# A change to a kernel

A Trainium2 kernel in Tile for eight cores. Each change is traced through the code before it is run; then its result is given, and at the end why.

## The reference

~~~python
import numpy as np
import jax
import jax.numpy as jnp
def _softmax(x, axis=-1):
    return jax.nn.softmax(x, axis=axis)
def _gelu(x):
    return jax.nn.gelu(x, approximate=True)
def _silu(x):
    return jax.nn.silu(x)
def _sigmoid(x):
    return jax.nn.sigmoid(x)
def _layernorm(x, axis=-1, eps=1e-05):
    m = jnp.mean(x, axis=axis, keepdims=True)
    v = jnp.var(x, axis=axis, keepdims=True)
    return (x - m) / jnp.sqrt(v + eps)
def _scatter_add(tgt, idx, src, axis=0):
    return tgt.at[idx].add(src)
def _segment_sum(src, seg, n):
    return jax.ops.segment_sum(src, seg, n)
kernel_name = 'mk_xattn_ffn_d1_seqx_r8_776fa1'
def setup_float32(seed: int=0):
    np.random.seed(seed)
    _w = jnp.asarray
    def _rec_inputs():
        import jax
        import jax.numpy as jnp
        _rk = jax.random.key(0)
        x = 7.22e-05 + 1 * jax.random.normal(jax.random.fold_in(_rk, 1), (16, 128, 256), jnp.float32)
        _lenS = 128 - jax.random.randint(jax.random.fold_in(_rk, 7), (16,), 0, max(1, 128 // 4) + 1, jnp.int32)
        _lenS2 = 128 - jax.random.randint(jax.random.fold_in(_rk, 8), (16,), 0, max(1, 128 // 4) + 1, jnp.int32)
        _ctx_512P = jax.random.normal(jax.random.fold_in(_rk, 11), (16, 16, 64), jnp.float32)
        _ctx_512c = jax.random.dirichlet(jax.random.fold_in(_rk, 511), 0.3 * jnp.ones((16,), jnp.float32), (16, 128))
        _ctx_512t = jnp.einsum('bsk,bkd->bsd', _ctx_512c, _ctx_512P)
        _ctx_512t = _ctx_512t * jax.lax.rsqrt(jnp.mean(jnp.square(_ctx_512t)) + 1e-12) * 0.953939
        ctx_512 = -0.000514642 + 1.00011 * (_ctx_512t + 0.3 * jax.random.normal(jax.random.fold_in(_rk, 611), (16, 128, 64), jnp.float32))
        return (x, ctx_512)
    x, ctx_512 = _rec_inputs()
    def _L0_xattn_setup():
        import jax, jax.numpy as jnp
        import numpy as np
        import math
        NUM_Q_HEADS = 32
        NUM_KV_HEADS = 8
        key = jax.random.key(0)
        k1, k2, k3 = jax.random.split(key, 3)
        B, S, E = (2, 256, 256)
        kv_E = NUM_KV_HEADS * (E // NUM_Q_HEADS)
        q = jax.random.normal(k1, (B, S, E), dtype=jnp.float32)
        k = jax.random.normal(k2, (B, S, kv_E), dtype=jnp.float32)
        v = jax.random.normal(k3, (B, S, kv_E), dtype=jnp.float32)
        return {'q': q, 'k': k, 'v': v}
    _L0_xattn_all = _L0_xattn_setup()
    _L0_xattn_in = {k: v for k, v in _L0_xattn_all.items() if k in ()}
    del _L0_xattn_all
    def _L0_ffn_setup():
        import jax, jax.numpy as jnp
        import numpy as np
        NUM_ACT = 2
        key = jax.random.key(0)
        k1, k2, k3, k4, k5 = jax.random.split(key, 5)
        B, S, D, I, E = (4, 64, 256, 512, 8)
        x = jax.random.normal(k1, (B, S, D), dtype=jnp.float32)
        gate_w = jax.random.normal(k2, (E, D), dtype=jnp.float32) * 0.02
        w1 = jax.random.normal(k3, (E, I, D), dtype=jnp.float32) * 0.02
        w2 = jax.random.normal(k4, (E, D, I), dtype=jnp.float32) * 0.02
        w3 = jax.random.normal(k5, (E, I, D), dtype=jnp.float32) * 0.02
        return {'x': x, 'gate_w': gate_w, 'w1': w1, 'w2': w2, 'w3': w3}
    _L0_ffn_all = _L0_ffn_setup()
    _L0_ffn_in = {k: v for k, v in _L0_ffn_all.items() if k in ('gate_w', 'w1', 'w2', 'w3')}
    del _L0_ffn_all
    return {'x': x, 'ctx_512': ctx_512, 'L0_ffn_gate_w': _L0_ffn_in['gate_w'], 'L0_ffn_w1': _L0_ffn_in['w1'], 'L0_ffn_w2': _L0_ffn_in['w2'], 'L0_ffn_w3': _L0_ffn_in['w3']}
def reference_float32(x, ctx_512, L0_ffn_gate_w, L0_ffn_w1, L0_ffn_w2, L0_ffn_w3):
    import jax
    import jax.numpy as jnp
    def _L0_xattn_ref(q, k, v):
        import jax, jax.numpy as jnp
        import numpy as np
        import math
        NUM_Q_HEADS = 32
        NUM_KV_HEADS = 8
        B, S, E = q.shape
        H, KV = (NUM_Q_HEADS, NUM_KV_HEADS)
        D = E // H
        G = H // KV
        scale = math.sqrt(D)
        qh = q.reshape(B, S, KV, G, D).transpose(0, 2, 3, 1, 4)
        kh = k.reshape(B, S, KV, D).transpose(0, 2, 1, 3)
        vh = v.reshape(B, S, KV, D).transpose(0, 2, 1, 3)
        scores = jnp.einsum('bkgsd,bktd->bkgst', qh, kh) / scale
        weights = jax.nn.softmax(scores, axis=-1)
        out = jnp.einsum('bkgst,bktd->bkgsd', weights, vh)
        return out.transpose(0, 3, 1, 2, 4).reshape(B, S, E)
    def _L0_ffn_ref(x, gate_w, w1, w2, w3):
        import jax, jax.numpy as jnp
        import numpy as np
        NUM_ACT = 2
        B, S, D = x.shape
        xt = x.reshape(-1, D)
        scores = jnp.einsum('ti,ei->te', xt, gate_w)
        probs = jax.nn.softmax(scores, axis=-1)
        expert_weights, expert_indices = jax.lax.top_k(probs, NUM_ACT)
        expert_weights = expert_weights / expert_weights.sum(axis=-1, keepdims=True)
        x1 = jax.nn.silu(jnp.einsum('ti,eoi->teo', xt, w1))
        x3 = jnp.einsum('ti,eoi->teo', xt, w3)
        expert_outs_all = jnp.einsum('teo,eio->tei', x1 * x3, w2)
        sel = jnp.take_along_axis(expert_outs_all, expert_indices[:, :, None], axis=1)
        out = jnp.einsum('tai,ta->ti', sel, expert_weights)
        return out.reshape(B, S, D)
    x = x + _L0_xattn_ref(_layernorm(x, axis=-1), ctx_512, ctx_512)
    x = x + _L0_ffn_ref(_layernorm(x, axis=-1), L0_ffn_gate_w, L0_ffn_w1, L0_ffn_w2, L0_ffn_w3)
    return x
_drawn_inputs = setup_float32
def setup_float32(seed=0):
    import zlib
    import numpy as np
    out = dict(_drawn_inputs(seed))
    spreads = {}
    factors = {'L0_ffn_gate_w': 5.254, 'L0_ffn_w1': 4.615, 'L0_ffn_w2': 4.568, 'L0_ffn_w3': 4.567}
    for name, (base, spread) in spreads.items():
        noise = np.random.default_rng([zlib.crc32(name.encode()), seed]).standard_normal(out[name].shape)
        drawn = base * np.exp(spread * noise) if base else spread * noise
        out[name] = jnp.asarray(drawn.astype(out[name].dtype))
    for name, factor in factors.items():
        out[name] = (out[name] * factor).astype(out[name].dtype)
    return out
def setup_inputs():
    return {k: jnp.asarray(v).astype(jnp.bfloat16) for k, v in setup_float32(0).items()}
def reference(**inputs):
    out = reference_float32(**{k: v.astype(jnp.float32) for k, v in inputs.items()})
    return jax.tree.map(lambda v: v.astype(jnp.bfloat16), out)
~~~

## The kernel

This version passes the check below.

~~~python
from contextlib import ExitStack
import numpy as np
import ml_dtypes
from concourse import bass, mybir
AF = mybir.ActivationFunctionType
OP = mybir.AluOpType
AX = mybir.AxisListType
F32 = mybir.dt.float32
F16 = mybir.dt.float16
I32 = mybir.dt.int32
BF = mybir.dt.bfloat16
PSUM = bass.MemoryType.PSUM
R8 = ("core_a", "core_b", "hbm")
SCALE = float(1.0 / np.sqrt(8.0))
K2MAX = 198.0
def input_shard_spec():
    return {
        "x": (R8, None, None),
        "ctx_512": (R8, None, None),
        "L0_ffn_w1": (R8, None, None),
        "L0_ffn_w2": (R8, None, None),
        "L0_ffn_w3": (R8, None, None),
    }
def slow_path(tc, S):
    nc = tc.nc
    V, A, T, G = nc.vector, nc.scalar, nc.tensor, nc.gpsimd
    xs, cs, idf, gT, wall = S["xs"], S["cs"], S["idf"], S["gT"], S["wall"]
    with tc.tile_pool(name="sl", bufs=1) as sl, tc.tile_pool(name="sps", bufs=1, space=PSUM) as sp:
        q = sl.tile([128, 2, 256], F32, name="sq")
        kf = sl.tile([128, 2, 64], F32, name="skf")
        o = sl.tile([128, 2, 256], F32, name="so")
        mv = sl.tile([128, 2, 2], F32, name="smv")
        st = sl.tile([128, 6], F32, name="sst")
        r = sl.tile([128, 2], F32, name="sr")
        x1 = sl.tile([128, 2, 256], F32, name="sx1")
        xT = sl.tile([128, 2, 2, 128], BF, name="sxT")
        xT32 = sl.tile([128, 2, 2, 128], F32, name="sxT32")
        gt = sl.tile([128, 2, 8], F32, name="sgt")
        def ln(dst, src):
            for b in range(2):
                V.bn_stats(st[:], src[:, b, :])
                V.bn_aggr(mv[:, b, :], st[:])
            V.tensor_scalar(r[:], mv[:, :, 1], 1e-5, None, OP.add)
            for b in range(2):
                G.tensor_tensor(r[:, b:b + 1], r[:, b:b + 1], S["mh"], OP.pow)
            for b in range(2):
                V.tensor_scalar(dst[:, b, :], src[:, b, :], mv[:, b, 0:1], r[:, b:b + 1], OP.subtract, OP.mult)
        ln(q, xs)
        V.tensor_copy(kf[:], cs[:])
        qt = sl.tile([8, 5, 128], F32, name="sqt")
        mx = sl.tile([128, 4], F32, name="smx")
        pe = sl.tile([128, 4, 128], F32, name="spe")
        pt = sl.tile([128, 4, 128], F32, name="spt")
        sm = sl.tile([128, 4], F32, name="ssm")
        xk = sl.tile([128, 40], F32, name="sxk")
        ov = sl.tile([128, 32], F32, name="sov")
        ps5 = sp.tile([8, 4, 128], F32, name="sps5")
        ps6 = sp.tile([8, 128], F32, name="sps6")
        pss = sp.tile([128, 4, 128], F32, name="spss")
        pso = sp.tile([128, 4, 8], F32, name="spso")
        for b in range(2):
            with tc.For_i(0, 8, 1) as kh:
                V.tensor_copy(xk[:, 0:32], q[:, b, bass.ds(kh * 32, 32)])
                V.tensor_copy(xk[:, 32:40], kf[:, b, bass.ds(kh * 8, 8)])
                for g in range(4):
                    T.transpose(ps5[:, g, :], xk[:, g * 8:g * 8 + 8], idf)
                T.transpose(ps6[:], xk[:, 32:40], idf)
                V.tensor_copy(qt[:, 0:4, :], ps5[:])
                V.tensor_copy(qt[:, 4, :], ps6[:])
                for g in range(4):
                    T.matmul(pss[:, g, :], qt[:, g, :], qt[:, 4, :], start=True, stop=True)
                V.reduce_max(mx[:], pss[:], axis=AX.X)
                V.tensor_tensor(pe[:], pss[:], mx[:].unsqueeze(2).to_broadcast([128, 4, 128]), OP.subtract)
                A.activation(pe[:], pe[:], AF.Exp, scale=SCALE)
                V.reduce_sum(sm[:], pe[:], axis=AX.X)
                V.reciprocal(sm[:], sm[:])
                for g in range(4):
                    T.transpose(pss[:, g, :], pe[:, g, :], idf)
                V.tensor_copy(pt[:], pss[:])
                for g in range(4):
                    T.matmul(pso[:, g, :], pt[:, g, :], xk[:, 32:40], start=True, stop=True)
                V.tensor_tensor(ov[:].rearrange("p (g d) -> p g d", d=8), pso[:],
                                sm[:].unsqueeze(2).to_broadcast([128, 4, 8]), OP.mult)
                V.tensor_copy(o[:, b, bass.ds(kh * 32, 32)], ov[:])
        V.tensor_tensor(x1[:], o[:], xs[:], OP.add)
        ln(q, x1)
        tp = sp.tile([128, 2, 128], F32, name="stp")
        lg = sp.tile([128, 8], F32, name="slg")
        m8 = sl.tile([128, 8], F32, name="sm8")
        ex = sl.tile([128, 8], F32, name="sex")
        dn = sl.tile([128, 1], F32, name="sdn")
        for b in range(2):
            for k in range(2):
                T.transpose(tp[:, k, :], q[:, b, k * 128:(k + 1) * 128], idf)
            V.tensor_copy(xT32[:, :, b, :], tp[:])
            V.tensor_copy(xT[:, :, b, :], tp[:])
            for k in range(2):
                T.matmul(lg[:], xT32[:, k, b, :], gT[:, k, :], start=(k == 0), stop=(k == 1))
            V.max(m8[:], lg[:])
            V.tensor_scalar(ex[:], lg[:], m8[:, 0:1], None, OP.subtract)
            A.activation(ex[:], ex[:], AF.Exp)
            V.scalar_tensor_tensor(gt[:, b, :], lg[:], m8[:, 1:2], ex[:], OP.is_ge, OP.mult)
            V.reduce_sum(dn[:], gt[:, b, :], axis=AX.X)
            V.reciprocal(dn[:], dn[:])
            V.tensor_scalar(gt[:, b, :], gt[:, b, :], dn[:], None, OP.mult)
        we = sl.tile([128, 4, 768], BF, name="swe")
        ge = sl.tile([128, 2], F32, name="sge")
        s1 = sl.tile([128, 256], BF, name="ss1")
        hT = sl.tile([128, 4, 256], BF, name="shT")
        h13 = sp.tile([128, 2, 256], F32, name="sh13")
        yp = sp.tile([128, 2, 256], F32, name="syp")
        with tc.For_i(0, 8, 1) as e:
            for c in range(4):
                V.tensor_copy(we[:, c, :], wall[c][:, bass.ds(e, 1), :].rearrange("p o f -> p (o f)"))
            V.tensor_copy(ge[:], gt[:, :, bass.ds(e, 1)].rearrange("p b o -> p (b o)"))
            for c in range(4):
                for j in range(2):
                    for k in range(2):
                        T.matmul(h13[:, j, :], we[:, c, (j * 2 + k) * 128:(j * 2 + k + 1) * 128],
                                 xT[:, k].rearrange("p b t -> p (b t)"), start=(k == 0), stop=(k == 1))
                A.activation(s1[:], h13[:, 0, :], AF.Silu)
                V.tensor_tensor(hT[:, c, :], h13[:, 1, :], s1[:], OP.mult)
            for b in range(2):
                for c in range(4):
                    T.matmul(yp[:, b, :], hT[:, c, b * 128:(b + 1) * 128], we[:, c, 512:768], start=(c == 0), stop=(c == 3))
                V.scalar_tensor_tensor(x1[:, b, :], yp[:, b, :], ge[:, b:b + 1], x1[:, b, :], OP.mult, OP.add)
        for b in range(2):
            V.tensor_copy(S["ob"][b][:], x1[:, b, :])
def kernel(tc, ins, outs):
    nc = tc.nc
    x, ctx, gate = ins["x"], ins["ctx_512"], ins["L0_ffn_gate_w"]
    w1, w2, w3 = ins["L0_ffn_w1"], ins["L0_ffn_w2"], ins["L0_ffn_w3"]
    out = outs[0]
    V, A, T, G = nc.vector, nc.scalar, nc.tensor, nc.gpsimd
    ET = mybir.EngineType
    eye = np.eye(128, dtype=np.float32)
    up = np.triu(np.ones((128, 128), np.float32))
    one = np.ones((128, 128), np.float32)
    iot = np.tile(np.arange(1, 129, dtype=np.float32)[None], (128, 1))
    gm = np.zeros((128, 4), np.float32)
    for p in range(128):
        gm[p, (p // 8) % 4] = 1.0
    ca_d = nc.inline_tensor(eye.astype(np.float16), name="c_a")
    cs_d = nc.inline_tensor(np.concatenate([gm, np.full((128, 1), -0.5, np.float32), np.full((128, 1), np.e, np.float32), eye[:, 0:8]], 1).copy(), name="c_s")
    cb_d = nc.inline_tensor(np.concatenate([eye, up, one, iot], 1).astype(ml_dtypes.bfloat16), name="c_b")
    cf_d = nc.inline_tensor(eye.copy(), name="c_f")
    with tc.tile_pool(name="sb", bufs=1) as sb, tc.tile_pool(name="wk", bufs=2) as wk:
        cs = sb.tile([128, 2, 64], BF, name="cs")
        xs = sb.tile([128, 2, 256], BF, name="xs")
        cm4 = sb.tile([128, 14], F32, name="cm4")
        idh = sb.tile([128, 128], F16, name="idh")
        gw = sb.tile([8, 256], BF, name="gw")
        w1n = sb.tile([128, 4, 256], BF, name="w1n")
        w3n = sb.tile([128, 4, 256], BF, name="w3n")
        w2n = sb.tile([128, 2, 512], BF, name="w2n")
        cb = sb.tile([128, 512], BF, name="cb")
        cf = sb.tile([128, 128], F32, name="cf")
        nc.sync.dma_start(out=xs[:], in_=x.rearrange("b p d -> p b d"))
        nc.scalar.dma_start(out=cs[:], in_=ctx.rearrange("b p d -> p b d"))
        nc.sync.dma_start(out=idh[:], in_=ca_d[:])
        nc.scalar.dma_start(out=cm4[:], in_=cs_d[:])
        nc.sync.dma_start(out=cb[:], in_=cb_d[:])
        nc.sync.dma_start(out=w1n[:], in_=w1.rearrange("e (c p) d -> p (e c) d", p=128))
        nc.sync.dma_start(out=w3n[:], in_=w3.rearrange("e (c p) d -> p (e c) d", p=128))
        nc.sync.dma_start(out=w2n[:], in_=w2.rearrange("e (c p) i -> p (e c) i", p=128))
        nc.sync.dma_start(out=gw[:], in_=gate[:, :])
        nc.sync.dma_start(out=cf[:], in_=cf_d[:])
        idb, upt, ones, iota = cb[:, 0:128], cb[:, 128:256], cb[:, 256:384], cb[:, 384:512]
        mhe = sb.tile([128, 2], F32, name="mhe")
        idf, mh, ebase, id8 = cf[:], mhe[:, 0:1], mhe[:, 1:2], cm4[0:8, 6:14]
        G.memset(mhe[:, 0:1], -0.5)
        G.memset(mhe[:, 1:2], float(np.e))
        wmine = [sb.tile([128, 768], BF, name=f"wmine{c}") for c in range(4)]
        wall = [sb.tile([128, 8, 768], BF, name=f"wall{c}") for c in range(4)]
        qT = [sb.tile([128, 2, 128], F16, name=f"qT{b}") for b in range(2)]
        kpad = [[sb.tile([128, 4, 128], F16, name=f"kpad{b}{h}") for h in range(2)] for b in range(2)]
        va = sb.tile([128, 2, 8, 9], BF, name="va")
        gT = sb.tile([128, 2, 8], F32, name="gT")
        x1 = sb.tile([128, 2, 256], F32, name="x1")
        xn = [sb.tile([128, 256], BF, name=f"xn{b}") for b in range(2)]
        mk = [sb.tile([128, 8], BF, name=f"mk{b}") for b in range(2)]
        gb = [sb.tile([128, 8], BF, name=f"gb{b}") for b in range(2)]
        P = [sb.tile([128, 8, 128], BF, name=f"P{b}") for b in range(2)]
        ST = [sb.tile([128, 8, 128], BF, name=f"ST{b}") for b in range(2)]
        xg = [sb.tile([128, 2, 256], BF, name=f"xg{h}") for h in range(4)]
        gsl = sb.tile([128, 8], F32, name="gsl")
        ob = [sb.tile([128, 256], BF, name=f"ob{b}") for b in range(2)]
        flag = sb.tile([128, 1], F32, name="flag")
        flags = sb.tile([128, 8, 1], F32, name="flags")
        redo = sb.tile([1, 1], I32, name="redo")
        cnti = sb.tile([1, 9], I32, name="cnti")
        warm = sb.tile([128, 512], BF, name="warm")
        lgh = [sb.tile([128, 8], F32, name=f"lgh{b}") for b in range(2)]
        m8 = [sb.tile([128, 8], F32, name=f"m8{b}") for b in range(2)]
        r2 = [sb.tile([128, 1], F32, name=f"r2{b}") for b in range(2)]
        mv2 = [sb.tile([128, 2], F32, name=f"mv2{b}") for b in range(2)]
        st2 = [sb.tile([128, 2, 6], F32, name=f"st2{b}") for b in range(2)]
        kmx = sb.tile([1, 1], F32, name="kmx")
        V.memset(warm[:], 0.0)
        G.memset(va[:], 1.0)
        G.memset(flag[:], 0.0)
        G.memset(cnti[:], 1)
        ged = sb.tile([128, 2], F32, name="ged")
        def gates_a(b):
            d = wk.tile([128, 1], F32, name="gd")
            V.tensor_scalar(d[:], m8[b][:, 1:2], m8[b][:, 0:1], r2[b][:], OP.subtract, OP.mult)
            G.tensor_tensor(ged[:, b:b + 1], ebase, d[:], OP.pow)
        def gates_b():
            g1 = wk.tile([128, 2], F32, name="gg1")
            g2 = wk.tile([128, 2], F32, name="gg2")
            t = [wk.tile([128, 8], F32, name="gt") for b in range(2)]
            return [
                lambda: V.tensor_scalar(g1[:], ged[:], 1.0, None, OP.add),
                lambda: V.reciprocal(g1[:], g1[:]),
                lambda: V.tensor_tensor(g2[:], ged[:], g1[:], OP.mult),
                lambda: V.tensor_tensor(g1[:], g1[:], g2[:], OP.subtract),
                lambda: [V.tensor_scalar(t[b][:], lgh[b][:], m8[b][:, 0:1], g1[:, b:b + 1], OP.is_ge, OP.mult) for b in range(2)],
                lambda: [V.scalar_tensor_tensor(gb[b][:], mk[b][:], g2[:, b:b + 1], t[b][:], OP.mult, OP.add) for b in range(2)],
            ]
        with tc.tile_pool(name="ps_tr", bufs=1, space=PSUM) as ptr, \
             tc.tile_pool(name="ps_av", bufs=2, space=PSUM) as pav, \
             tc.manual_schedule(engines={ET.PE, ET.Activation, ET.DVE, ET.Pool}):
            cst = ExitStack()
            cc = cst.enter_context(tc.collective(replica_groups=[list(range(8))], shared_outs=[w[:] for w in wall], sems=4))
            sct = ExitStack()
            psc = sct.enter_context(tc.tile_pool(name="ps_sc", bufs=2, space=PSUM))
            sm = ptr.tile([128, 512], F32, name="sm")
            nc.scalar.preload_act_table(AF.Exp)
            def dummy(n, dst, w=240, o=144):
                for _ in range(n):
                    T.matmul(dst[:, o:o + w], warm[:, 0:128], warm[:, 0:w], start=True, stop=True)
            dummy(7, sm, 512, 0)
            def w_tr(c):
                tp = w_tr13(c)
                w_tr2(c, tp)
                return tp
            def w_tr13(c):
                tp = ptr.tile([128, 768], BF, name="tr")
                for wi, wn in ((0, w1n), (1, w3n)):
                    for k in range(2):
                        T.transpose(tp[:, (wi * 2 + k) * 128:(wi * 2 + k + 1) * 128], wn[:, c, k * 128:(k + 1) * 128], idb)
                return tp
            def w_tr2(c, tp):
                for k in range(2):
                    T.transpose(tp[:, 512 + k * 128:640 + k * 128], w2n[:, k, c * 128:(c + 1) * 128], idb)
            def w_send(c, tp, eng):
                (A.copy if eng is A else V.tensor_copy)(wmine[c][:], tp[:])
                return cc.remote_dma_broadcast_einops(wall[c][:], wmine[c][:], remote_sem=cc.sems[c], repeat="R p f -> S p R f")
            csr = cs[:].rearrange("p b (k d) -> p b k d", d=8)
            kd = [wk.tile([128, 8, 4, 8], F16, name="kd") for b in range(2)]
            mv = [wk.tile([128, 2], F32, name="mv") for b in range(2)]
            rs1 = [wk.tile([128, 1], F32, name="rs1") for b in range(2)]
            kps, qps = {}, {}
            def kdup(b):
                V.tensor_copy(kd[b][:], csr[:, b].unsqueeze(2).to_broadcast([128, 8, 4, 8]))
            def ktr(b):
                for hf in range(2):
                    if b:
                        kps[b, hf] = sm[:].bitcast(F16)[:, hf * 128:hf * 128 + 128]
                    else:
                        kps[b, hf] = pav.tile([128, 128], F16, name="ops")[:]
                    T.transpose(kps[b, hf], kd[b][:, hf * 4:(hf + 1) * 4, :, :].rearrange("p k s d -> p (k s d)"), idh[:])
            def kmul(b, hf, gs, act=False):
                for g in gs:
                    if act:
                        A.activation(kpad[b][hf][:, g], kps[b, hf], AF.Copy, scale=cm4[:, g:g + 1])
                    else:
                        V.tensor_scalar(kpad[b][hf][:, g], kps[b, hf], cm4[:, g:g + 1], None, OP.mult)
            def qtr(b, pool, nm, copy):
                qps = pool.tile([128, 2, 128], F16, name=nm)
                for hf in range(2):
                    T.transpose(qps[:, hf, :], q[b][:, hf * 128:(hf + 1) * 128], idh[:])
                copy(qT[b][:], qps[:])
            scs, pts, opss = {}, {}, {}
            def qk(i):
                b, hf, rp = i // 4, (i // 2) % 2, i % 2
                sc = scs[i] = psc.tile([128, 2, 512], F32, name="sc")
                for g in range(4):
                    for rr in range(2):
                        r = rp * 2 + rr
                        T.matmul(sc[:, rr, g * 128:(g + 1) * 128],
                                 kpad[b][hf][32 * r:32 * r + 32, g, :],
                                 qT[b][32 * r:32 * r + 32, hf, :],
                                 start=True, stop=True, tile_position=(32 * r, 0))
            def ex(i):
                pts[i] = wk.tile([128, 2, 512], BF, name="pT", bufs=4)
                A.activation(pts[i][:], scs[i][:], AF.Exp, scale=SCALE)
            def new_ops(h):
                if h not in opss:
                    opss[h] = pav.tile([128, 512], F32, name="ops")
                return opss[h]
            def o9(h):
                return opss[h][:, 0:144].rearrange("p (h d) -> p h d", d=9)
            def av(i):
                b, hf, rp = i // 4, (i // 2) % 2, i % 2
                new_ops(i // 2)
                ops = o9(i // 2)
                for rr in range(2):
                    kh = rp * 2 + rr
                    for g in range(4):
                        T.matmul(ops[:, kh * 4 + g, :], pts[i][:, rr, g * 128:(g + 1) * 128], va[:, b, hf * 4 + kh, :], start=True, stop=True)
            xts = {}
            def half_ops(h):
                b, hf = h // 2, h % 2
                ops = o9(h)
                rs = wk.tile([128, 16], F32, name="rs")
                o = wk.tile([128, 16, 8], F32, name="o")
                xh = x1[:, b, hf * 128:(hf + 1) * 128]
                return [
                    lambda: V.reciprocal(rs[:], ops[:, 0:16, 8]),
                    lambda: V.tensor_tensor(o[:], ops[:, 0:16, 0:8], rs[:].unsqueeze(2).to_broadcast([128, 16, 8]), OP.mult),
                    lambda: V.tensor_tensor(xh, o[:].rearrange("p h d -> p (h d)"), xs[:, b, hf * 128:(hf + 1) * 128], OP.add),
                    lambda: V.bn_stats(st2[b][:, hf, :], xh),
                ]
            def half_a(h):
                for f in half_ops(h):
                    f()
            def half_t(h, copy, xps=None):
                b, hf = h // 2, h % 2
                xps = sm[:, 0:128] if xps is None else xps
                T.transpose(xps, x1[:, b, hf * 128:(hf + 1) * 128], idf)
                xts[h] = wk.tile([128, 128], F32, name="xT")
                copy(xts[h][:], xps)
            lg1 = sm[:, 400:408]
            def half_l(h):
                if h == 3:
                    T.matmul(lg1, xts[h][:], gT[:, 1, :], start=False, stop=True)
                else:
                    T.matmul(sm[:, 384 + 8 * h:392 + 8 * h], xts[h][:], gT[:, h % 2, :], start=True, stop=h < 2)
            def half_s(h):
                b, hf = h // 2, h % 2
                lg = sm[:, 384 + 8 * h:392 + 8 * h]
                if hf == 0:
                    V.tensor_copy(lgh[b][:], lg)
                else:
                    V.tensor_tensor(lgh[b][:], lgh[b][:], lg, OP.add)
            ve2s, nmr = {}, {}
            def ln2_a(b):
                V.bn_aggr(mv2[b][:], st2[b][:].rearrange("p h s -> p (h s)"))
            def ln2_b(b):
                ve2s[b] = wk.tile([128, 1], F32, name="ve2")
                V.tensor_scalar(ve2s[b][:], mv2[b][:, 1:2], 1e-5, None, OP.add)
                G.tensor_tensor(r2[b][:], ve2s[b][:], mh, OP.pow)
            def xnorm_a(b):
                nmr[b] = wk.tile([128, 1], F32, name="nmr")
                V.tensor_scalar(nmr[b][:], mv2[b][:, 0:1], -1.0, r2[b][:], OP.mult, OP.mult)
            def xnorm_b(b):
                A.activation(xn[b][:], x1[:, b, :], AF.Identity, scale=r2[b][:], bias=nmr[b][:])
            def top2_a(b):
                V.max(m8[b][:], lg1 if b else lgh[b][:])
            def top2_b(b):
                V.tensor_scalar(mk[b][:], lg1 if b else lgh[b][:], m8[b][:, 1:2], None, OP.is_ge)
            pos = {}
            def cums(b):
                cums_a(b)
                cums_b(b)
            def cums_b(b):
                cps = sm[:, 416 + 8 * b:424 + 8 * b]
                pos[b] = wk.tile([128, 8], F32, name="pos")
                V.tensor_tensor(pos[b][:], cps, mk[b][:], OP.mult)
            def cums_a(b):
                cps = sm[:, 416 + 8 * b:424 + 8 * b]
                if b:
                    T.matmul(cps, ones, mk[0][:], start=True, stop=False)
                T.matmul(cps, upt, mk[b][:], start=(b == 0), stop=True)
            def hot(b, e0, e1, eng=V):
                for e in range(e0, e1):
                    eng.tensor_scalar(P[b][:, e, :], iota, pos[b][:, e:e + 1], None, OP.is_equal)
            st = [wk.tile([128, 6], F32, name="st") for b in range(2)]
            ve = [wk.tile([128, 1], F32, name="ve") for b in range(2)]
            q = [wk.tile([128, 256], F16, name="q") for b in range(2)]
            V.bn_stats(st[0][:], xs[:, 0, :])
            V.bn_aggr(mv[0][:], st[0][:])
            V.tensor_scalar(ve[0][:], mv[0][:, 1:2], 1e-5, None, OP.add)
            G.tensor_tensor(rs1[0][:], ve[0][:], mh, OP.pow)
            kdup(0)
            ktr(0)
            dummy(2, sm)
            V.tensor_scalar(q[0][:], xs[:, 0, :], mv[0][:, 0:1], rs1[0][:], OP.subtract, OP.mult)
            kmul(0, 0, range(4), act=True)
            kmul(0, 1, range(2))
            qtr(0, ptr, "tr", V.tensor_copy)
            dummy(2, sm)
            kmul(0, 1, range(2, 4))
            V.bn_stats(st[1][:], xs[:, 1, :])
            kdup(1)
            V.bn_aggr(mv[1][:], st[1][:])
            V.tensor_scalar(ve[1][:], mv[1][:, 1:2], 1e-5, None, OP.add)
            G.tensor_tensor(rs1[1][:], ve[1][:], mh, OP.pow)
            gmn = wk.tile([8, 1], F32, name="gmn")
            gwc = wk.tile([8, 256], F32, name="gwc")
            qk(0)
            ex(0)
            qk(1)
            ex(1)
            dummy(5, sm)
            ktr(1)
            tp = w_tr13(0)
            kmul(1, 0, range(4))
            V.tensor_scalar(q[1][:], xs[:, 1, :], mv[1][:, 0:1], rs1[1][:], OP.subtract, OP.mult)
            G.tensor_copy(va[:, :, :, 0:8], csr)
            qk(2)
            ex(2)
            w_tr2(0, tp)
            inc = w_send(0, tp, V)
            qk(3)
            ex(3)
            qtr(1, pav, "ops", V.tensor_copy)
            dummy(2, new_ops(0))
            av(0)
            V.reduce_sum(gmn[:], gw[:], axis=AX.X)
            kmul(1, 1, range(4))
            ks = wk.tile([128, 128], F32, name="ks")
            kr = wk.tile([128, 16], F32, name="kr")
            km = wk.tile([128, 1], F32, name="km")
            G.tensor_scalar(gmn[:], gmn[:], 1.0 / 256, None, OP.mult)
            G.tensor_scalar(gwc[:], gw[:], gmn[:], None, OP.subtract)
            G.tensor_tensor(ks[:], cs[:].rearrange("p b f -> p (b f)"), cs[:].rearrange("p b f -> p (b f)"), OP.mult)
            qk(4)
            ex(4)
            av(1)
            tp = w_tr(1)
            half_a(0)
            w_send(1, tp, V)
            qk(5)
            ex(5)
            av(2)
            dummy(4, new_ops(1))
            for k in range(2):
                T.transpose(sm[:, 432 + 8 * k:440 + 8 * k], gwc[:, k * 128:(k + 1) * 128], id8)
            V.tensor_copy(gT[:].rearrange("p k e -> p (k e)"), sm[:, 432:448])
            qk(6)
            ex(6)
            av(3)
            half_t(0, V.tensor_copy)
            dummy(3, opss[1])
            half_a(1)
            qk(7)
            ex(7)
            nc.scalar.preload_act_table(AF.Silu)
            av(4)
            tp = w_tr(2)
            w_send(2, tp, V)
            sct.close()
            psy = sct.enter_context(tc.tile_pool(name="ps_y", bufs=1, space=PSUM))
            yb = [psy.tile([128, 512], F32, name=f"yb{i}") for i in range(4)]
            av(5)
            half_l(0)
            f = half_ops(2)
            f[0]()
            f[1]()
            half_t(1, V.tensor_copy)
            dummy(3, yb[0])
            f[2]()
            half_s(0)
            ln2_a(0)
            f[3]()
            ln2_b(0)
            av(6)
            dummy(2, yb[0])
            av(7)
            half_l(1)
            half_t(2, A.copy, yb[2][:, 0:128])
            tp = w_tr(3)
            dummy(3, yb[0])
            f = half_ops(3)
            f[0]()
            half_s(1)
            f[1]()
            top2_a(0)
            f[2]()
            top2_b(0)
            half_t(3, A.copy, yb[3][:, 0:128])
            cums_a(0)
            f[3]()
            dummy(3, yb[0])
            half_l(2)
            half_l(3)
            dummy(3, yb[0])
            xnorm_a(0)
            ln2_a(1)
            cums_b(0)
            xnorm_b(0)
            ln2_b(1)
            hot(0, 0, 1)
            top2_a(1)
            hot(0, 1, 2)
            top2_b(1)
            hot(0, 2, 4)
            cums_a(1)
            for b in range(2):
                T.matmul(sm[:, 432:440], ones, mk[b][:], start=(b == 0), stop=(b == 1))
            V.tensor_scalar(cnti[0:1, 0:8], sm[0:1, 432:440], 1.0, 128.0, OP.max, OP.min)
            cums_b(1)
            xnorm_a(1)
            xnorm_b(1)
            w_send(3, tp, A)
            hot(1, 0, 2)
            hot(1, 2, 4)
            cm = wk.tile([1, 1], F32, name="cm")
            V.reduce_max(cm[:], sm[0:1, 432:440], axis=AX.X)
            V.tensor_copy(lgh[1][:], lg1)
            dummy(3, yb[0])
            _, vals = nc.values_load_multi_w_load_instructions(
                cnti[:], engines=[ET.PE], min_val=1, max_val=128,
                skip_runtime_bounds_check_because="DVE clamps the counts to 1..128")
            gxt = [(yb[0][:, 0:256], yb[1][:, 0:256]), (yb[2][:, 0:256], yb[2][:, 256:512]),
                   (yb[3][:, 0:256], yb[3][:, 256:512]), (yb[2][:, 0:256], yb[2][:, 256:512])]
            def gather(p, bs=(0, 1)):
                for b in bs:
                    for k in range(2):
                        T.matmul(gxt[p][k], xn[b][:, k * 128:(k + 1) * 128],
                                 P[b][:, p * 2:p * 2 + 2, :].rearrange("p e s -> p (e s)"),
                                 start=(b == 0 and (k == 0 or p == 0)), stop=(b == 1 and (k == 1 or p == 0)))
            gather(0)
            gather(1)
            hot(0, 4, 8, G)
            A.copy(xg[0][:, 0, :], gxt[0][0])
            V.tensor_copy(xg[0][:, 1, :], gxt[0][1])
            A.copy(xg[1][:].rearrange("p k s -> p (k s)"), yb[2][:])
            V.tensor_scalar(cm[:], cm[:], 128.5, None, OP.is_gt)
            hot(1, 4, 8)
            gates_a(0)
            gates_a(1)
            V.reduce_sum(kr[:], ks[:].rearrange("p (k d) -> p k d", d=8), axis=AX.X)
            V.reduce_max(km[:], kr[:], axis=AX.X)
            for c in range(4):
                cc.wait_inc(cc.sems[c], inc, acquire=[wall[c][:]])
            yp = [yb[0], yb[1], yb[3], yb[2]]
            hb = [pav.tile([128, 2, 2, 128], F32, name="ops") for i in range(2)] + [ptr.tile([128, 2, 2, 128], F32, name="tr")]
            nreg = []
            def shapes(es):
                rs = [T.shape_register(e) for e in es]
                nreg.extend(rs)
                one = (vals[8], vals[8])
                T.move_shape(rs, [[(vals[8], vals[e]), one, one, one] for e in es])
            def up_unit(n, c, p):
                h = hb[n % 3]
                for j in range(2):
                    e = p * 2 + j
                    for hh in range(2):
                        for k in range(2):
                            o_ap, x_ap = h[:, hh, j, :], xg[p][:, k, j * 128:(j + 1) * 128]
                            if n > 2:
                                o_ap, x_ap = o_ap.shape_from_register(nreg[e]), x_ap.shape_from_register(nreg[e])
                            T.matmul(o_ap, wall[c][:, e, hh * 256 + k * 128:hh * 256 + (k + 1) * 128], x_ap, start=(k == 0), stop=(k == 1))
                s1 = wk.tile([128, 2, 128], BF, name="s1", bufs=3)
                A.activation(s1[:], h[:, 0], AF.Silu)
                hT = wk.tile([128, 2, 128], BF, name="hT", bufs=4)
                V.tensor_tensor(hT[:], h[:, 1], s1[:], OP.mult)
                return c, p, hT
            def down_unit(c, p, hT):
                for j in range(2):
                    T.matmul(yp[p][:, j * 256:(j + 1) * 256], hT[:, j, :], wall[c][:, p * 2 + j, 512:768],
                             start=(c == 0 and j == 0), stop=(c == 3 and j == 1))
            order = [(c, p) for p0 in (0, 2) for c in range(2) for p in (p0, p0 + 1)] + [(c, p) for c in (2, 3) for p in range(4)]
            queue = []
            ysb = [sb.tile([128, 512], BF, name=f"ysb{p}") for p in range(4)]
            SG = [sb.tile([128, 8, 128], BF, name=f"SG{b}") for b in range(2)]
            stp = sm[:].bitcast(BF).rearrange("p (e t) -> p e t", e=8)
            fin = sm[:].rearrange("p (b d) -> p b d", b=2)
            def st_tr(b):
                for e in range(8):
                    T.transpose(stp[:, e, :], P[b][:, e, :], idb)
            def st_cp(b, h, copy):
                copy(ST[b][:, h * 4:h * 4 + 4, :], stp[:, h * 4:h * 4 + 4, :])
            def st_gate(b, h):
                e0, e1 = h * 4, h * 4 + 4
                G.tensor_tensor(SG[b][:, e0:e1, :], ST[b][:, e0:e1, :], gsl[:, e0:e1].unsqueeze(2).to_broadcast([128, 4, 128]), OP.mult)
            def comb(p, bs=(0, 1)):
                for b in bs:
                    for j in range(2):
                        T.matmul(fin[:, b, :], SG[b][:, 2 * p + j, :], ysb[p][:, j * 256:(j + 1) * 256],
                                 start=(p == 0 and b == 0 and j == 0), stop=(p == 3 and b == 1 and j == 1))
            gops = gates_b()
            for n, (c, p) in enumerate(order):
                queue.append(up_unit(n, c, p))
                if n == 0:
                    shapes(range(4))
                    shapes(range(4, 8))
                    gather(2)
                if n == 1:
                    A.copy(xg[2][:].rearrange("p k s -> p (k s)"), yb[3][:])
                    gather(3)
                if n == 2:
                    A.copy(xg[3][:].rearrange("p k s -> p (k s)"), yb[2][:])
                    T.transpose(sm[0:1, 0:128], km[:], idf)
                    V.reduce_max(kmx[:], sm[0:1, 0:128], axis=AX.X)
                    V.scalar_tensor_tensor(flag[0:1, :], kmx[:], K2MAX, cm[:], OP.is_gt, OP.add)
                if n == 3:
                    st_tr(0)
                    st_cp(0, 0, V.tensor_copy)
                if n == 4:
                    st_cp(0, 1, V.tensor_copy)
                if n == 5:
                    st_tr(1)
                    st_cp(1, 0, A.copy)
                if n == 6:
                    st_cp(1, 1, A.copy)
                if n == 8:
                    for e in range(8):
                        for b in range(2):
                            T.matmul(sm[:, 440 + e:441 + e], P[b][:, e, :], gb[b][:, e:e + 1], start=(b == 0), stop=(b == 1))
                    V.tensor_copy(gsl[:], sm[:, 440:448])
                    for h in range(2):
                        for b in range(2):
                            st_gate(b, h)
                if 2 <= n and gops:
                    gops.pop(0)()
                if n >= 2:
                    c, p, hT = queue.pop(0)
                    down_unit(c, p, hT)
                    if c == 3:
                        (A.copy if p else V.tensor_copy)(ysb[p][:], yp[p][:])
            for i in range(2):
                c, p, hT = queue.pop(0)
                down_unit(c, p, hT)
                if i == 0:
                    comb(0)
                    V.tensor_copy(ysb[2][:], yp[2][:])
                    comb(1)
            for j in range(2):
                A.copy(ysb[3][:, j * 256:(j + 1) * 256], yp[3][:, j * 256:(j + 1) * 256])
            comb(2)
            comb(3)
            every = [sb.tile([128, 8, 256], BF, name=f"every{b}") for b in range(2)]
            cst.close()
            ov = out.rearrange("(r b) p d -> p r b d", b=2)
            def publish(src, fl=False):
                with tc.collective(replica_groups=[list(range(8))], shared_outs=[t[:] for t in every] + [flags[:]] * fl, sems=2 + fl) as cc:
                    if fl:
                        incf = cc.remote_dma_broadcast_einops(flags[:], flag[:], remote_sem=cc.sems[2], repeat="R p f -> S p R f")
                    for b in range(2):
                        src(b)
                        inc = cc.remote_dma_broadcast_einops(every[b][:], ob[b][:], remote_sem=cc.sems[b], repeat="R p f -> S p R f")
                    for b in range(2):
                        cc.wait_inc(cc.sems[b], inc, acquire=[every[b][:]])
                    if fl:
                        cc.wait_inc(cc.sems[2], incf, acquire=[flags[:]])
                nc.sync.dma_start(out=ov[:, :, 0, :], in_=every[0][:])
                nc.scalar.dma_start(out=ov[:, :, 1, :], in_=every[1][:])
            publish(lambda b: V.tensor_tensor(ob[b][:], fin[:, b, :], x1[:, b, :], OP.add), True)
            V.reduce_max(redo[:], flags[0:1, :, 0], axis=AX.X)
            sct.close()
        slow = nc.values_load(redo[:], min_val=0, max_val=2)
        with tc.If(slow != 0):
            slow_path(tc, dict(xs=xs, cs=cs, idf=idf, mh=mh, gT=gT, wall=wall, ob=ob))
            publish(lambda b: None)
~~~

## The check

Each version is built for the chip and then run in the instruction-level simulator with its race detector on. The run must end, and the outputs must be finite and agree with the reference within bounds. A version can fail by a data race, a semaphore race, a deadlock, NaN or inf, wrong values, a read of memory that it has not written, or a refusal by the build. The simulator fills memory that was never written with NaN and refuses most reads of bytes that still belong to an earlier tile. Tile gives a tile its slot at its first write; tiles of one tag take their slots in the order in which the code first writes them, while other ready work may be reordered; a deadlock over slots is found when the kernel is built. The race detector takes semaphore waits and drains, with what follows from them, as order. Queue order serves between TensorE's matmuls and transposes, except in the row-tile case below; on another engine it does not order a compute instruction's write after an earlier compute instruction's read, whatever the distance. It also counts as data races, when nothing orders them, two engines on one PSUM bank and 32-partition quadrant, reads included; two matmuls from different row tiles of one tiling mode into one bank and quadrant; and two Pool instructions in which different Q7 cores both read or both write the same 16 partitions, the cores being counted from each operand's start partition. A wait on an engine's compute instruction covers its earlier compute instructions. Most reads of SBUF or PSUM bytes last written under another tensor's name are refused, padding included.

## Change 1, to the kernel above

~~~diff
--- before.py
+++ after.py
@@ -355,11 +355,11 @@
                 cums_a(b)
                 cums_b(b)
             def cums_b(b):
-                cps = sm[:, 416 + 8 * b:424 + 8 * b]
+                cps = yb[1][:, 8 * b:8 * b + 8]
                 pos[b] = wk.tile([128, 8], F32, name="pos")
                 V.tensor_tensor(pos[b][:], cps, mk[b][:], OP.mult)
             def cums_a(b):
-                cps = sm[:, 416 + 8 * b:424 + 8 * b]
+                cps = yb[1][:, 8 * b:8 * b + 8]
                 if b:
                     T.matmul(cps, ones, mk[0][:], start=True, stop=False)
                 T.matmul(cps, upt, mk[b][:], start=(b == 0), stop=True)
@@ -425,7 +425,7 @@
             qk(5)
             ex(5)
             av(2)
-            dummy(4, new_ops(1))
+            dummy(5, new_ops(1))
             for k in range(2):
                 T.transpose(sm[:, 432 + 8 * k:440 + 8 * k], gwc[:, k * 128:(k + 1) * 128], id8)
             V.tensor_copy(gT[:].rearrange("p k e -> p (k e)"), sm[:, 432:448])
@@ -433,14 +433,13 @@
             ex(6)
             av(3)
             half_t(0, V.tensor_copy)
-            dummy(3, opss[1])
+            dummy(4, opss[1])
             half_a(1)
             qk(7)
             ex(7)
             nc.scalar.preload_act_table(AF.Silu)
             av(4)
             tp = w_tr(2)
-            w_send(2, tp, V)
             sct.close()
             psy = sct.enter_context(tc.tile_pool(name="ps_y", bufs=1, space=PSUM))
             yb = [psy.tile([128, 512], F32, name=f"yb{i}") for i in range(4)]
@@ -453,26 +452,27 @@
             dummy(3, yb[0])
             f[2]()
             half_s(0)
-            ln2_a(0)
             f[3]()
-            ln2_b(0)
             av(6)
-            dummy(2, yb[0])
             av(7)
+            w_send(2, tp, V)
             half_l(1)
             half_t(2, A.copy, yb[2][:, 0:128])
             tp = w_tr(3)
-            dummy(3, yb[0])
+            dummy(4, yb[0])
             f = half_ops(3)
             f[0]()
+            ln2_a(0)
             half_s(1)
             f[1]()
+            ln2_b(0)
+            f[2]()
+            half_s(1)
             top2_a(0)
-            f[2]()
+            half_t(3, A.copy, yb[3][:, 0:128])
+            f[3]()
             top2_b(0)
-            half_t(3, A.copy, yb[3][:, 0:128])
             cums_a(0)
-            f[3]()
             dummy(3, yb[0])
             half_l(2)
             half_l(3)
@@ -489,16 +489,16 @@
             hot(0, 2, 4)
             cums_a(1)
             for b in range(2):
-                T.matmul(sm[:, 432:440], ones, mk[b][:], start=(b == 0), stop=(b == 1))
-            V.tensor_scalar(cnti[0:1, 0:8], sm[0:1, 432:440], 1.0, 128.0, OP.max, OP.min)
+                T.matmul(yb[1][:, 16:24], ones, mk[b][:], start=(b == 0), stop=(b == 1))
+            V.tensor_scalar(cnti[0:1, 0:8], yb[1][0:1, 16:24], 1.0, 128.0, OP.max, OP.min)
             cums_b(1)
+            cm = wk.tile([1, 1], F32, name="cm")
+            V.reduce_max(cm[:], yb[1][0:1, 16:24], axis=AX.X)
             xnorm_a(1)
             xnorm_b(1)
             w_send(3, tp, A)
             hot(1, 0, 2)
             hot(1, 2, 4)
-            cm = wk.tile([1, 1], F32, name="cm")
-            V.reduce_max(cm[:], sm[0:1, 432:440], axis=AX.X)
             V.tensor_copy(lgh[1][:], lg1)
             dummy(3, yb[0])
             _, vals = nc.values_load_multi_w_load_instructions(
~~~

### Trace

1. The diff, hunk by hunk.
 - `cums_a`/`cums_b`: the cumulative-count PSUM columns move from `sm[:, 416+8b:424+8b]` to `yb[1][:, 8b:8b+8]`.
 - `dummy(4, new_ops(1))` becomes 5 and `dummy(3, opss[1])` becomes 4: warm-up matmuls into columns 144:384 of one "ops" bank.
 - `w_send(2, tp, V)` moves from before `sct.close()` to after `av(7)`: tag "tr", `wmine[2]`, `wall[2]`, `cc.sems[2]`.
 - `ln2_a(0)`, `ln2_b(0)` move later: `mv2[0]`, `ve2`, `r2[0]`. One `dummy(2, yb[0])` is dropped and one `dummy(3, yb[0])` becomes 4.
 - Around `half_ops(3)`: `f[2]()`, `half_t(3, ...)`, `f[3]()` and `top2_b(0)` are reordered, and a `half_s(1)` line is added before `top2_a(0)`: `lgh[0]`, `sm[:, 392:400]`.
 - The counts move from `sm[:, 432:440]` to `yb[1][:, 16:24]`, with `cnti` and `cm` reading there. `cm` is computed earlier.

2. The cumulative counts in `yb[1]`. Who writes those bytes before the first read? `cums_a(0)` issues `T.matmul(cps, upt, mk[0][:], start=True, stop=True)` on columns 0:8, and `cums_b(0)` reads exactly 0:8 later. For b=1, `ones` with `start=True` then `upt` with `start=False, stop=True` write 8:16. The `start=True` clears the written-bits of the whole bank, as the Trainium skill's PSUM page states, but the group for columns 0:8 is already closed and its data stays. The counts then start at 16:24 with `start=(b == 0)`, and by then both earlier groups are closed. Data in 8:16 is untouched when `cums_b(1)` reads it. No partial sum is lost.

3. Later use of `yb[1]`. `gather(0)` writes `yb[1][:, 0:256]` through `gxt[0][1]`. Its readers before that are `cums_b(0)`, the `cnti` clamp, `cums_b(1)` and `cm`, all written earlier in the code, on DVE. The tile dependency tracking places waits for a PE write after these DVE reads, and bank sharing within one tensor is serialized the same way. `cm` was moved in front of the gather's code, and it was in front before too. `yb[1]` takes its slot at `cums_a(0)` now; the "ps_y" pool opens after `sct.close()`, with one tag per tile, so no other tile of that tag competes. Each operand is legal: DVE reads one PSUM input plus SBUF `mk`, and the partition slices start at 0. Closed.

4. The dummies. `dst[:, 144:384]` of a 512-column F32 tile fits its bank. Before `new_ops(1)`'s dummies, `av(2)` wrote inside columns 0:144 with complete start/stop matmuls; clearing bits there loses nothing, because `av(3)` also uses `start=True, stop=True`. The dummies read `warm`, which is memset. Closed.

5. `w_send(2, tp, V)` later. Can DVE and PE wait on each other? PE order: `w_tr(2)`, `av(5)`, `half_l(0)`, transpose for half 1, dummies, `av(6)`, `av(7)`, `half_l(1)`, transpose for half 2, `w_tr(3)`. DVE order: first half operations, `half_t(1)` copy, f[2], `half_s(0)`, f[3], then the copy into `wmine[2]`. `w_tr(3)` needs the single "tr" slot, released by that copy. The copy needs only `w_tr(2)`, and the DVE work in front of it needs PE work up to the half-1 transpose. No wait points backwards. `wmine[2]` still has one writer, and `cc.sems[2]` still gets one broadcast and one wait of `inc`.

6. `ln2_a(0)` reads both slots of `st2[0]`, filled by `half_a(0)` and `half_a(1)`, far earlier. `ln2_b(0)` gives `r2[0]`, first read in `xnorm_a(0)`, after it. `ve2` has two buffers and two tiles. `half_t(3)` transposes `x1[:, 1, 128:256]`, written by `f[2]`, which is now in front of it; `f[3]` only takes statistics of the same bytes. `cums_a(0)` still follows `top2_b(0)`. All of this is order-preserving.

7. The two `half_s(1)` lines. Does the diff remove the first? The lines after the change read:
 `f[0]()`, `ln2_a(0)`, `half_s(1)`, `f[1]()`, `ln2_b(0)`, `f[2]()`, `half_s(1)`, `top2_a(0)`.
 The first is a context line and stays; the second has a plus. With h=1, b=0, hf=1, so the branch is `V.tensor_tensor(lgh[b][:], lgh[b][:], lg, OP.add)`, an accumulation in place, not an idempotent copy. `lg` is `sm[:, 392:400]`, written once by `half_l(1)` with `start=True, stop=True`.
 Run by hand: `half_s(0)` sets `lgh[0] = L0`; the first `half_s(1)` gives L0 + L1; the second gives L0 + 2·L1. Does anything overwrite `sm[:, 392:400]` with zeros between? `half_t(2)` and `half_t(3)` use `yb`, and the dummies use `yb[0]`. Nothing touches it.

8. Consequence. `top2_a(0)` takes `m8[0]` from `lgh[0]`, `top2_b(0)` makes `mk[0]`, and `gates_a(0)` and `gates_b` use the same tensors. For the 128 tokens of block 0 on every core, the router sees the second 128 features at double weight. L1 is as large as L0, with gate weights drawn alike, so many tokens select different experts and nearly all get different gate values. Block 1 uses `lg1` directly and is unaffected.

9. Could another path hide it? The slow path recomputes logits from `xs`, but runs only when `flag` is nonzero: a count above 128.5 or a key norm squared above 198. With 256 tokens, two of eight experts, counts are near 64, and keys of eight values of order one stay far below 198. The flag is expected to remain zero, so the faulty result is published. The FFN term uses weights near 0.09 with widths 256 and 512, so its size is comparable with or above that of `x1`; wrong experts move the output by order one.

10. Weighing. The PSUM move, the later send and the reordering close in steps 2 to 6, without a race or a cycle. All values remain finite and the counts are clamped. The doubled accumulation is certain on every schedule, because DVE executes both additions. The forecast is finite outputs that differ from the reference.

Verdict before the run: it gives wrong values (chance of passing: 3 in 100).

### Result

The version gave wrong values.

~~~text
AssertionError: relative error 2.956015e-01 > 2e-2
assert 0.2956014665532955 < 0.02
~~~

## Trying a fix

Step 7 found it: the added `half_s(1)` before `top2_a(0)` doubles the second half's logits in `lgh[0]`, so relative error 2.956015e-01 exceeds 2e-2. One addition must remain; dropping the added line leaves it at its original place and keeps the reordering.

~~~diff
--- before.py
+++ after.py
@@ -468,5 +468,4 @@
             ln2_b(0)
             f[2]()
-            half_s(1)
             top2_a(0)
             half_t(3, A.copy, yb[3][:, 0:128])
~~~

With one `half_s(1)` left, `lgh[0]` is L0 + L1 again when `top2_a(0)` reads it, so experts and gates of block 0 match the reference. The remaining line follows `half_l(1)` in the code, and no tile, semaphore or count changes. The waits traced in steps 2 to 6 make a race or slot fault in the moved send or the `yb[1]` columns unlikely. Chance of passing: 95 in 100.

The patched version passed the check.

The run confirms the cure: with one `half_s(1)` left, the outputs agree within bounds; the patched version was not run on a chip. No order is added, and every other part of change 1 stays, so nothing is given up. The moved `yb[1]` columns, the later `w_send(2, tp, V)` and the extra dummies passed together; no run tested any of them alone.

## Why change 1 failed

The rule comes from the code: an accumulating step must run once per term. A helper that copies may be called again without harm while neither its source nor its destination has changed since the first call, but one that takes the `OP.add` branch into its own input may not. A chip would execute both additions too, so the result would be wrong there. In the kernel before the change `half_s(1)` is called once, and that alone protected the sum.

The trace in hindsight. The forecast was right. Step 7 decided it: it read the first `half_s(1)` as context, the second as added, and ran the in-place add by hand. Step 8 holds for block 1's output. `cums_a(1)` adds the sums of `mk[0]`, so block 1's slots in `P[1]` move with block 0's choice, but a slot only says where a token's row is kept, and each token still gets its own experts and gates as long as no expert holds more than 128 tokens. The result settles step 9's doubt that the slow path might hide the fault: the published output was wrong. The patched version differs from the failing one only by the added call, so its pass ties the whole failure to that line.

To carry over. When a change reorders calls of helper closures, count the calls of each helper before and after, and check whether a repeated one accumulates in place, as `half_s(1)` does into `lgh[0]`.
